# A change to a kernel

A Trainium2 kernel in Tile. Each change is traced through the code before it is run; then its result is given, and at the end why.

## The inputs

From the reference program:

~~~python
kernel_name = 'mk_prb_d4_jaxref_r8_2ae51d'
~~~

The reference program's inputs, by name, type and shape:

~~~text
L0_attn_x: float32 [16, 256, 128]
L0_attn_log_A: float32 [128, 64]
L0_attn_B_param: float32 [128, 64]
L0_attn_C_param: float32 [128, 64]
L0_attn_D_param: float32 [128]
L0_attn_log_dt: float32 [128]
L0_attn_ln_gamma: float32 [128]
L0_attn_ln_beta: float32 [128]
L0_attn_W_out: float32 [128, 128]
L0_attn_b_out: float32 [128]
L0_ffn_ln_scale: float32 [128]
L0_ffn_ln_bias: float32 [128]
L0_ffn_gate_w: float32 [8, 128]
L0_ffn_Wg: float32 [8, 128, 256]
L0_ffn_Wu: float32 [8, 128, 256]
L0_ffn_Wd: float32 [8, 256, 128]
L0_ffn_sWg: float32 [128, 256]
L0_ffn_sWu: float32 [128, 256]
L0_ffn_sWd: float32 [256, 128]
L1_attn_Wq: float32 [128, 128]
L1_attn_Wk: float32 [128, 128]
L1_attn_Wv: float32 [128, 128]
L1_attn_Wo: float32 [128, 128]
L1_attn_bo: float32 [128]
L1_ffn_w_gate: int32 [384, 128]
L1_ffn_w_up: int32 [384, 128]
L1_ffn_w_down: int32 [128, 384]
L2_attn_Wq: float32 [128, 128]
L2_attn_bq: float32 [128]
L2_attn_Wk: float32 [128, 128]
L2_attn_bk: float32 [128]
L2_attn_Wv: float32 [128, 128]
L2_attn_bv: float32 [128]
L2_attn_Wo: float32 [128, 128]
L2_attn_bo: float32 [128]
L2_ffn_w1_w: float32 [512, 128]
L2_ffn_w1_s: float32 [512]
L2_ffn_w2_w: float32 [512, 128]
L2_ffn_w2_s: float32 [512]
L2_ffn_h1_w: float32 [512, 512]
L2_ffn_h1_s: float32 [512]
L2_ffn_h2_w: float32 [512, 512]
L2_ffn_h2_s: float32 [512]
L2_ffn_w3_w: float32 [128, 512]
L2_ffn_w3_s: float32 [128]
L3_attn_Wq: float32 [128, 128]
L3_attn_Wk: float32 [128, 128]
L3_attn_Wv: float32 [128, 128]
L3_attn_Wo: float32 [128, 128]
L3_ffn_cn_w1: float32 [128, 128]
L3_ffn_cn_b1: float32 [128]
L3_ffn_cn_w2: float32 [128, 64]
L3_ffn_cn_b2: float32 [64]
L3_ffn_cn_w3: float32 [64, 32]
L3_ffn_cn_b3: float32 [32]
L3_ffn_cn_w4: float32 [32, 1]
L3_ffn_cn_b4: float32 [1]
L3_ffn_gc_w1: float32 [128, 64]
L3_ffn_gc_b1: float32 [64]
L3_ffn_gc_w2: float32 [64, 32]
L3_ffn_gc_b2: float32 [32]
L3_ffn_gc_w3: float32 [32, 1]
L3_ffn_gc_b3: float32 [1]
L3_ffn_adaptive_range: float32 [1]
~~~

## The kernel

This version passes the check below. Parts that the changes do not touch are left out, as marked.

~~~python
from contextlib import ExitStack, contextmanager
import numpy as np
import concourse.bass as bass
import concourse.tile as tile
from concourse import mybir
from concourse._compat import with_exitstack
F32 = mybir.dt.float32
BF16 = mybir.dt.bfloat16
I32 = mybir.dt.int32
AF = mybir.ActivationFunctionType
ALU = mybir.AluOpType
AX = mybir.AxisListType
PSUM = bass.MemoryType.PSUM
DRAM = bass.MemoryType.DRAM
P = 128
B, S, D = 16, 256, 128
NBLK = 8
NT = 4
E = 8
EPS = 1e-5
ISQ = float(1.0 / np.sqrt(8.0))
NEG = -1e30
HALVES = (range(0, 4), range(4, 8))
SLOTS = 256
TILES = B * S // SLOTS + E - 1
CONST = dict(ident=128, bones=128, twist=128, hmask=2, hone=2, pick=128, after=64, before=64)
CONST0 = dict(fine=16, coarse=16, rank=8, upper=128, fills=8, lower=64, tileno=TILES, rowno=1)
PK0 = dict(log_a=64, bpar=64, cpar=64, log_dt=64, dpar=32, lns=1, lnb=1, gate=8, gamma=1, beta=1, wout=128, bout=128)
PK1 = dict(wq=256, wk=256, wv=128, wo=128)
# ... lines 30 to 36 stand in the diff
    for name, n in spec.items():
        out[name] = slice(at, at + n)
        at += n
    return out, at
@with_exitstack
def program(ctx: ExitStack, tc: tile.TileContext, x, consts, consts0, rows, pk0, w0s, w0e, pk1, pk1i, pk2, pk3, out):
    nc = tc.nc
    cp = ctx.enter_context(tc.tile_pool(name="keep", bufs=1))
    dp = ctx.enter_context(tc.tile_pool(name="dram", bufs=1, space=DRAM))
    psum = {}
    def bank(name):
        return psum["now"].tile([P, 512], F32, tag="ps", name=name)
# ... lines 49 to 51 left out
    def banks(singles, pairs):
        with ExitStack() as st:
            tag = f"{len(psum)}_{singles}"
            psum["now"] = st.enter_context(
                tc.tile_pool(name=f"ps{tag}", bufs=singles, space=PSUM, reuse_waits="tile")
            )
            if pairs:
                psum["pairs"] = st.enter_context(
                    tc.tile_pool(name=f"pp{tag}", bufs=pairs, space=PSUM, reuse_waits="tile")
                )
            psum[tag] = True
            yield
    order = mybir.DependencyInfo(mybir.DependencyClass.NoSync, mybir.DependencyReason.DATA)
    def load(pool, src, spec, name, dt=F32, eng=None, behind=None):
# ... lines 66 to 68 left out
        if behind:
            tc.add_manual_dep(d.ins, behind.ins.name, order, reason="not ahead of it")
        return {k: t[:, s] for k, s in cols.items()}
    X = [cp.tile([P, NT, D], F32, tag=f"x{i}", name=f"x{i}") for i in range(NBLK)]
    xv = x.rearrange("(i n p) d -> i p n d", p=P, n=NT)
    ov = out.rearrange("(i n p) d -> i p n d", p=P, n=NT)
    xin = [nc.sync.dma_start(out=X[0], in_=xv[0])]
    early = ctx.enter_context(ExitStack())
    wp = early.enter_context(tc.tile_pool(name="l0w", bufs=1))
    W0 = load(wp, pk0, PK0, "pk0", eng=nc.scalar)
    W0.update(load(wp, consts0, CONST0, "consts0", eng=nc.scalar))
    C = load(cp, consts, CONST, "consts", eng=nc.scalar)
    for i in range(1, NBLK):
        xin.append(nc.sync.dma_start(out=X[i], in_=xv[i]))
    row = cp.tile([P, 2, D], F32, tag="row", name="row")
    ident = C["ident"]
# ... lines 85 to 87 left out
    xT = [cp.tile([P, 512], F32, tag=f"xT{i}", name=f"xT{i}") for i in range(NBLK)]
    def mm(o, l, r, start=True, stop=True):
        nc.tensor.matmul(o, l, r, start=start, stop=stop)
    def inv_std(pool, mv, n, name):
        v = pool.tile([P, n], F32, tag="rvar", name=f"v_{name}")
        r = pool.tile([P, n], F32, tag="rstd", name=name)
        nc.gpsimd.tensor_tensor(v, mv[:, :, 1], power[:, 0:n], ALU.add)
        nc.gpsimd.tensor_tensor(r, v, power[:, 16 : 16 + n], ALU.pow)
        return r
# ... lines 97 to 101 left out
        for _ in range(3):
# ... lines 103 to 106 left out
    def stats(pool, src, mv, name):
        st = pool.tile([P, NT, 6], F32, tag="bst", name=name)
        for t in range(NT):
            nc.vector.bn_stats(st[:, t, :], src[:, t, :])
            nc.vector.bn_aggr(mv[:, t, :], st[:, t, :])
    def normalise(dst, src, mv, r, at):
        for t in range(NT):
            nc.vector.tensor_scalar(
                dst[:, t, :], src[:, t, :], mv[:, at + t, 0:1], r[:, at + t : at + t + 1],
                ALU.subtract, ALU.mult,
            )
    def transpose4(src, name):
        ps = bank(name)
        for t in range(NT):
            nc.tensor.transpose(ps[:, t * P : (t + 1) * P], src[:, t, :], ident)
        return ps
    negm = []
    for n in range(2):
        t = cp.tile([P, 4, 2, 4, 2, 16], F32, tag=f"negm{n}", name=f"negm{n}")
        nc.gpsimd.memset(t, 0.0)
        negm.append(t)
    vals = []
    for n in range(2):
        t = cp.tile([P, 8, 8, 2, 16], F32, tag=f"vals{n}", name=f"vals{n}")
        nc.gpsimd.memset(t, 0.0)
        for j in range(2):
            nc.gpsimd.memset(t[64 * j : 64 * j + 64, :, :, j, 8:9], 1.0)
        vals.append(t)
    pick, after, before = (cp.tile([P, n], BF16, tag=k, name=k) for k, n in (("pick", 128), ("after", 64), ("before", 64)))
    def norm_steps(pool, blocks, layer, into=None):
        n = len(blocks) * NT
# ... lines 138 to 145 stand in the diff
            yield
            ps = transpose4(t, f"xnT{layer}_{i}")
            nc.scalar.copy(xT[i], ps)
            yield
    with early, banks(8, 0), tc.tile_pool(name="l0", bufs=2) as sp:
        shared = wp.tile([P, 6, 128], F32, tag="shared", name="shared")
        nc.sync.dma_start(out=shared.rearrange("p a b -> p (a b)"), in_=w0s)
        nc.sync.dma_start(out=row, in_=rows)
        W1 = load(cp, pk1, PK1, "pk1", eng=nc.sync)
        ones2 = wp.tile([P, P], F32, tag="ones2", name="ones2")
        nc.vector.memset(ones2, 1.0)
        sync = mybir.DependencyInfo(mybir.DependencyClass.Sync, mybir.DependencyReason.DATA)
        Z = wp.tile([P, 3, B, D], F32, tag="Z", name="Z")
# ... lines 159 to 161 left out
        for hf in range(2):
            XS.append(dp.tile([TILES * SLOTS, D], F32, tag=f"XS{hf}", name=f"XS{hf}"))
            YS.append(dp.tile([TILES * SLOTS, D], F32, tag=f"YS{hf}", name=f"YS{hf}"))
            flat = XS[hf].rearrange("(p n) d -> p n d", p=P)
            n = TILES * SLOTS // P
            fills.append([(flat[:, k : min(k + B, n), :], zero[:, 0 : min(B, n - k), :]) for k in range(0, n, B)])
        HN = NBLK // 2 * NT
        N = NBLK * NT
        scatters = [[], []]
        xn = [wp.tile([P, NT, D], F32, tag=f"xn{i}", name=f"xn{i}") for i in range(NBLK)]
        small = lambda name, hf, *shape: sp.tile([P, *shape], F32, tag=name, name=f"{name}_{hf}")
        V = nc.vector
        mvs, lgs = {}, {}
        def clear(hf):
            for o, i in fills[hf]:
                zeroed[hf].append(nc.sync.dma_start(out=o, in_=i))
        def spread(hf, ns):
            if hf not in mvs:
                mvs[hf] = small("mv0", hf, HN, 2)
            for n in ns:
                stats(sp, X[HALVES[hf][n]], mvs[hf][:, n * NT : (n + 1) * NT, :], f"st0_{hf}{n}")
        def scales(hf):
            mv = mvs[hf]
            v = small("rv0", hf, 2, HN)
            V.tensor_scalar(v[:, 0], mv[:, :, 1], EPS, None, ALU.add)
# ... lines 187 to 197 left out
        def plain(hf, n, by_act):
            i = HALVES[hf][n]
            mv, r, _, off, _, _ = mvs[hf]
# ... lines 201 to 234 left out
        slots = cp.tile([P, 2, 2, HN], I32, tag="slots", name="slots")
        top = [cp.tile([P, N], F32, tag=f"m{k}", name=f"m{k}") for k in range(2)]
        rows_of = wp.tile([P, 2, TILES], I32, tag="rows", name="rows")
        def route(hf):
# ... lines 239 to 241 left out
            wide = lambda a: a.unsqueeze(2).to_broadcast([P, HN, E])
# ... lines 243 to 295 left out
            base = full("base")
# ... lines 297 to 318 left out
        def scatter(hf, n, k):
# ... lines 320 to 325 left out
            for z in zeroed[hf]:
                tc.add_manual_dep(d.ins, z.ins.name, sync, reason="zeros before slots")
# ... lines 328 to 427 left out
        def again(i):
            return wp.tile([P, NT, D], F32, tag=f"xn{i}", name=f"xn1_{i}")
        def shared_expert(i):
# ... lines 431 to 441 left out
            xf = X[i].rearrange("p t d -> p (t d)")
            nc.vector.tensor_tensor(xf, xf, py, ALU.add)
        jobs = [(hf, j) for hf in range(2) for j in range(TILES)]
        live, experts = {}, {}
# ... lines 446 to 468 left out
        def turn_slots(k):
# ... lines 470 to 473 left out
            v["xT"] = sp.tile([P, SLOTS], F32, tag="xsT", name=f"xsT{k}", bufs=3)
# ... lines 475 to 509 left out
        def mixed(i):
            po = bank(f"po0_{i}")
            for t in range(NT):
                mm(po[:, t * P : (t + 1) * P], yT[:, t % 2, 2 * i + t // 2, :], mix, t == 0, t == NT - 1)
            xf = X[i].rearrange("p t d -> p (t d)")
# ... lines 515 to 522 left out
        with tc.manual_schedule(engines=ordered):
# ... lines 524 to 569 left out
        with tc.manual_schedule(engines=ordered):
# ... lines 571 to 589 left out
        with tc.manual_schedule(engines=ordered):
# ... lines 591 to 605 left out
        with tc.manual_schedule(engines=ordered | {mybir.EngineType.Pool}):
# ... lines 607 to 613 left out
            for k in range(NJ):
# ... lines 615 to 629 left out
                if 0 <= n < 12:
                    combine(0, n)
                    if n == 7:
                        norms.append(norm_steps(sp, (0, 1), 1, again))
                    if n == 11:
                        norms.append(norm_steps(sp, (2,), 1, again))
                if norms and next(norms[0], True):
                    norms.pop(0)
            for f in norms:
                for _ in f:
                    pass
        for k, t in (("pick", pick), ("after", after), ("before", before)):
            nc.vector.tensor_copy(t, C[k])
        left = [(0, n) for n in range(12, HN)] + [(1, n) for n in range(HN)]
        for hn in left[:6]:
            fetch_outputs(*hn)
        def rest():
            waiting = left[6:]
            for k in range(0, len(left), 2):
                for hn in left[k : k + 2]:
                    combine(*hn)
                    if waiting:
                        fetch_outputs(*waiting.pop(0))
                yield
                done = left[k + 1]
                if done[1] % NT == NT - 1:
                    yield from norm_steps(fp, (HALVES[done[0]][done[1] // NT],), 1)
    lp = ctx.enter_context(tc.tile_pool(name="late", bufs=1))
    W3 = load(lp, pk3, PK3, "pk3", eng=nc.sync, behind=stored)
    fp = ctx.enter_context(tc.tile_pool(name="work", bufs=2))
    until2 = ctx.enter_context(ExitStack())
    W2 = load(until2.enter_context(tc.tile_pool(name="late2", bufs=1)), pk2, PK2, "pk2", eng=nc.sync, behind=stored)
    def norm_half(blocks, layer, keep=None):
        mv = fp.tile([P, 4 * NT, 2], F32, tag="mv", name=f"mv{layer}_{blocks[0]}")
        for n, i in enumerate(blocks):
            stats(fp, X[i], mv[:, n * NT : (n + 1) * NT, :], f"st{layer}_{i}")
        r = inv_std(fp, mv, 4 * NT, f"r{layer}_{blocks[0]}")
        made = {}
        for n, i in enumerate(blocks):
            t = (keep or fp).tile([P, NT, D], F32, tag=f"xn{i}" if keep else "xn", name=f"xn{layer}_{i}")
            made[i] = t
            normalise(t, X[i], mv, r, n * NT)
# ... lines 672 to 678 stand in the diff
        def project(i):
            name = f"{layer}_{i}"
            t = blk[i] = dict(cx=ap_.tile([P, NT, D], F32, tag="cx", name=f"cx_{name}", bufs=3))
            for k in ("Qp", "Kp"):
                t[k] = ap_.tile([P, 2, 512], F32, tag=k, name=f"{k}_{name}")
            for k in ("Qm", "Km"):
                t[k] = ap_.tile([P, 2, 8, 2, 64], F32, tag=k, name=f"{k}_{name}")
            for T in range(2):
                ps = bank(f"pq{T}_{name}")
                mm(ps, w["wq"][:, T * P : (T + 1) * P], xT[i])
                nc.scalar.copy(t["Qp"][:, T, :], ps)
                for j in range(2):
                    nc.scalar.activation(t["Qm"][:, T, :, j, :], chunks(ps), AF.Copy, scale=C["hmask"][:, j : j + 1])
                yield
            for T in range(2):
                ps = bank(f"pk{T}_{name}")
                mm(ps, w["wk"][:, T * P : (T + 1) * P], xT[i])
                nc.scalar.copy(t["Kp"][:, T, :], ps)
                for j in range(2):
                    nc.vector.tensor_scalar(
                        t["Km"][:, T, :, j, :], chunks(t["Kp"][:, T, :]), C["hmask"][:, j : j + 1],
                        C["hone"][:, j : j + 1], ALU.mult, ALU.add,
                    )
                yield
            ps = bank(f"pv_{name}")
            for c in range(8):
                for j in range(2):
                    mm(
                        ps[64 * j : 64 * j + 64, c * 64 : (c + 1) * 64],
                        xT[i][:, c * 64 : (c + 1) * 64], w["wv"][:, 64 * j : 64 * j + 64],
                    )
            for j in range(2):
                r = slice(64 * j, 64 * j + 64)
                nc.scalar.copy(vals[i % 2][r, :, :, j, 0:8], ps[r].rearrange("p (c h k) -> p c h k", c=8, h=8))
            yield
        def score(tiles, lhs, rhs, parts, wide, cut, mask):
            for T in range(2):
                for c, at, k0, k1 in parts:
                    for g in range(4):
                        r = slice(32 * g, 32 * g + 32)
# ... lines 719 to 733 left out
        def maxima(i, bl, step):
# ... lines 735 to 744 left out
            wide = 128 if step == 2 else 256
# ... lines 746 to 778 left out
        def weights(i, bl, step):
# ... lines 780 to 786 left out
            wide = 128 if step == 2 else 256
            E = t["E", bl, step] = ap_.tile([P, 4, 2 * wide], F32, tag=f"E{step}", name=f"E{step}_{name}", bufs=1)
# ... lines 789 to 792 left out
            for n in range(2):
                nc.scalar.activation(E[:, 2 * n : 2 * n + 2, :], se[n][:, :, 0 : 2 * wide], AF.Exp, scale=ISQ)
                if late:
                    for _, at in parts:
                        d = E.rearrange("p g (t q) -> p g t q", t=2)[:, 2 * n : 2 * n + 2, :, at : at + 64]
                        for j in range(2):
                            r = slice(64 * j, 64 * j + 64)
                            nc.gpsimd.affine_select(
                                out=d[r], in_=d[r], pattern=[[0, 2], [0, 2], [1, 64]], compare_op=ALU.is_ge, fill=0.0,
                                base=0, channel_multiplier=-1,
                            )
        def context(i, bl):
            t, name = blk[i], f"{layer}_{i}_{bl}"
            ps = bank(f"av_{name}")
            for n, (c, step, at, wide) in enumerate(((0, 0, 0, 256), (1, 1, 64, 256), (3, 1, 0, 256), (2, 2, 0, 128))):
                nq = 256 - 64 * c
                for T in range(2):
                    for g in range(4):
                        mm(
                            ps[32 * g : 32 * g + 32, (T + 1) * S - nq : (T + 1) * S],
                            vals[i % 2][:, 4 * bl + c, 4 * T + g].rearrange("p j k -> p (j k)"),
                            t["E", bl, step][:, g, T * wide + at : T * wide + at + nq], n == 0 and T == 0, n == 3 and T == 1,
                        )
            cu = t["cu", bl] = ap_.tile([P, 2, S], F32, tag="cu", name=f"cu_{name}")
            nc.scalar.copy(cu, ps.rearrange("p (t q) -> p t q", t=2))
        def divide(i, bl):
            t, name = blk[i], f"{layer}_{i}_{bl}"
            ps = bank(f"cu_{name}")
            for c in range(2):
                for T in range(2):
                    nc.tensor.transpose(
                        ps[:, (2 * c + T) * P : (2 * c + T + 1) * P], t["cu", bl][:, T, c * P : (c + 1) * P], ident
                    )
            p3 = ps.rearrange("p (h k) -> p h k", k=16)
            rd = ap_.tile([P, 32, 1], F32, tag="rd", name=f"rd_{name}")
            nc.vector.reciprocal(rd, p3[:, :, 8:9])
            nc.vector.tensor_tensor(
                t["cx"][:, 2 * bl : 2 * bl + 2, :].rearrange("p c (h k) -> p (c h) k", k=8), p3[:, :, 0:8],
                rd.to_broadcast([P, 32, 8]), ALU.mult,
            )
        def turn(i):
            name = f"{layer}_{i}"
            ps = transpose4(blk[i]["cx"], f"cxT_{name}")
            cT[i] = kp_.tile([P, 512], F32, tag="cT", name=f"cT_{name}", bufs=keep)
            nc.scalar.copy(cT[i], ps)
        seqs = [(i, bl) for i in blocks for bl in range(2)]
# ... lines 839 to 844 stand in the diff
                now, last, old = (seqs[k] if 0 <= k < len(seqs) else None for k in (s, s - 1, s - 2))
                if now and now[1] == 0 and now[0] != blocks[-1]:
                    coming = project(blocks[blocks.index(now[0]) + 1])
                for step in range(3):
                    if now:
# ... lines 850 to 855 stand in the diff
                        if turns:
                            turn(turns.pop())
                    elif step > 0:
                        next(coming, None)
                    if dense:
                        dense(s, 2 * step, cT)
                    if last:
                        weights(*last, step)
                    if old and step == (1 if late else 0):
                        divide(*old)
                        if old[1] == 1:
                            turns.append(old[0])
                    if step == 0:
                        next(coming, None)
                    if dense:
                        dense(s, 2 * step + 1, cT)
                if now:
                    shift(*now)
                if s < 3:
                    next(beside, None)
                if dense:
                    dense(s, 6, cT)
            for i in turns:
                turn(i)
            if dense:
                dense(len(seqs) + 2, 6, cT)
        return cT
    with tc.tile_pool(name="l1w", bufs=1) as wp:
        I1 = load(wp, pk1i, PK1I, "pk1i", dt=I32)
# ... lines 885 to 890 left out
        def gate(i, c):
            ps = bank(f"g1_{i}_{c}")
            mm(ps, F1["gate"][:, c * P : (c + 1) * P], xT[i])
            t = hs[i, c] = wp.tile([P, 512], F32, tag="h", name=f"h1_{i}_{c}", bufs=4)
            nc.scalar.activation(t, ps, AF.Tanh, scale=0.5)
            hs[i, c] = (t, ps)
        def up(i, c):
            t, g = hs[i, c]
            nc.vector.scalar_tensor_tensor(t, t, 1.0, g, ALU.add, ALU.mult)
            ps = bank(f"u1_{i}_{c}")
            mm(ps, F1["up"][:, c * P : (c + 1) * P], xT[i])
            nc.vector.tensor_tensor(t, t, ps, ALU.mult)
            hs[i, c] = t
        def down(i, cT):
            po = bank(f"po1_{i}")
            for t in range(NT):
                ot, ts_ = po[:, t * P : (t + 1) * P], slice(t * P, (t + 1) * P)
                for c in range(3):
                    mm(ot, hs[i, c][:, ts_], F1["down"][:, c * P : (c + 1) * P], c == 0, False)
                mm(ot, cT[i][:, ts_], W1["wo"], False, True)
            xf = X[i].rearrange("p t d -> p (t d)")
            nc.vector.tensor_tensor(xf, xf, po, ALU.add)
            nc.vector.tensor_tensor(X[i], X[i], row[:, 0].unsqueeze(1).to_broadcast([P, NT, D]), ALU.add)
        def dense(s, gap, cT):
            i, odd = s // 2 - 1, s % 2
            if s == 2 and gap == 0:
                whole()
            if 0 <= i < NBLK and (gap, odd) in ((2, 0), (2, 1)):
                gate(i, odd)
            if 0 <= i < NBLK and (gap, odd) in ((3, 0), (3, 1)):
                up(i, odd)
                if odd:
                    gate(i, 2)
            if 0 <= i < NBLK and (gap, odd) == (6, 1):
                up(i, 2)
            if (gap, odd) == (6, 0) and i >= 1:
# ... lines 927 to 939 stand in the diff
            w3, W2["w3"].rearrange("p (c o) -> p c o", c=4), W2["s3"].unsqueeze(1).to_broadcast([P, 4, 128]), ALU.mult
        )
        def window(i):
            qkv = []
            for n in ("q", "k", "v"):
                ps = bank(f"p{n}2_{i}")
                mm(ps, W2["w" + n], xT[i])
                t = sp.tile([P, 2, S], F32, tag=n + "2", name=f"{n}2_{i}")
                nc.scalar.activation(t.rearrange("p b s -> p (b s)"), ps, AF.Identity, bias=W2["b" + n])
                qkv.append(t)
            yield
            q, k, v = qkv
            sc = []
            for j in range(3):
                pr = sp.tile([P, 2, S], F32, tag="pr2", name=f"pr2_{i}_{j}", bufs=3)
                nc.gpsimd.tensor_tensor(pr[:, :, j:], q[:, :, j:], k[:, :, 0 : S - j], ALU.mult)
                ps = bank(f"s2_{i}_{j}").rearrange("p (b s) -> p b s", b=2)
                for b in range(2):
                    mm(ps[:, b, j:], C["bones"], pr[:, b, j:])
                sc.append(ps)
            m = sp.tile([P, 2, S], F32, tag="m2", name=f"m2_{i}")
# ... lines 961 to 963 left out
            den = sp.tile([P, 2, S], F32, tag="den2", name=f"den2_{i}")
            y = sp.tile([P, 2, S], F32, tag="y2", name=f"y2_{i}")
            for j in range(3):
                e = den if j == 0 else sp.tile([P, 2, S], F32, tag="e2", name=f"e2_{i}_{j}")
                nc.vector.tensor_tensor(e[:, :, j:], sc[j][:, :, j:], m[:, :, j:], ALU.subtract)
                nc.scalar.activation(e[:, :, j:], e[:, :, j:], AF.Exp, scale=ISQ)
                if j == 0:
                    nc.gpsimd.tensor_tensor(y, e, v, ALU.mult)
                else:
                    ev = sp.tile([P, 2, S], F32, tag="ev2", name=f"ev2_{i}_{j}")
                    nc.gpsimd.tensor_tensor(ev[:, :, j:], e[:, :, j:], v[:, :, 0 : S - j], ALU.mult)
                    nc.vector.tensor_tensor(y[:, :, j:], y[:, :, j:], ev[:, :, j:], ALU.add)
                    nc.vector.tensor_tensor(den[:, :, j:], den[:, :, j:], e[:, :, j:], ALU.add)
            nc.vector.reciprocal(den, den)
# ... lines 978 to 992 stand in the diff
                    mm(pb, W2["w2"][:, c * P : (c + 1) * P], xT[i])
                    nc.scalar.activation(h0[:, c, :], pa, AF.Silu, scale=W2["s1"][:, c : c + 1])
                    nc.vector.scalar_tensor_tensor(
                        h0[:, c, :], pb, W2["s2"][:, c : c + 1], h0[:, c, :], ALU.mult, ALU.mult
                    )
                yT = next(steps)
                prev = h0
# ... lines 1000 to 1011 stand in the diff
                nc.vector.tensor_tensor(X[i], X[i], row[:, 1].unsqueeze(1).to_broadcast([P, NT, D]), ALU.add)
                for t in range(NT):
                    ot, ts_ = po[:, t * P : (t + 1) * P], slice(t * P, (t + 1) * P)
                    mm(ot, yT[:, ts_], W2["wo"], True, False)
                    for c in range(4):
                        mm(ot, prev[:, c, ts_], w3[:, c, :], False, c == 3)
# ... lines 1018 to 1211 stand in the diff
    for name, a in parts.items():
        a = np.asarray(a)
        out[: a.shape[0], cols[name]] = a
    return out
def constants():
    i = np.arange(P)
    twist = np.zeros((P, P), np.float32)
    for to, of, sign in ((0, 64, 1), (32, 96, -1), (64, 0, -1), (96, 32, 1)):
        twist[of + np.arange(32), to + np.arange(32)] = sign
    slot, odd = i % 16, (i // 16) % 2
    own = odd[:, None] == np.arange(2)[None, :]
    return pack(CONST, dict(
        ident=np.eye(P),
        bones=(i[:, None] // 8 == i[None, :] // 8),
        twist=twist,
# ... lines 1227 to 1229 left out
        after=np.where(np.arange(64)[None, :] > (i % 64)[:, None], NEG, 0.0),
        before=np.where(np.arange(64)[None, :] < (i % 64)[:, None], NEG, 0.0),
    )), pack(CONST0, dict(
        fine=np.broadcast_to(15 - np.arange(16), (P, 16)),
        coarse=np.broadcast_to(240 - 16 * np.arange(16), (P, 16)),
        rank=np.broadcast_to(8 - np.arange(8), (P, 8)),
        upper=i[:, None] < i[None, :],
        fills=np.broadcast_to(SLOTS * np.arange(8), (P, 8)),
        lower=np.broadcast_to((np.arange(E)[None, :] < np.arange(E)[:, None]).reshape(1, -1), (P, E * E)),
        tileno=np.broadcast_to(np.arange(TILES), (P, TILES)),
        rowno=i[:, None],
    ))
def per_partition(v, rows=P):
    return np.asarray(v).reshape(-1, rows).T
def across(v, n=P):
    v = np.asarray(v).reshape(1, -1)
    return np.broadcast_to(v, (n, v.shape[1]))
def chunked(w):
    w = np.asarray(w)
    return w.reshape(-1, P, w.shape[1]).transpose(1, 0, 2).reshape(P, -1)
def paired(w):
    return np.asarray(w).reshape(P, 8, 2, 8).transpose(0, 2, 1, 3).reshape(P, 128)
def states(a):
    return np.asarray(a).reshape(2, 64, 64).transpose(0, 2, 1).reshape(P, 64)
def direct(d):
    out = np.zeros((4, 32, 2, 16), np.float32)
    out[:, 15] = np.asarray(d).reshape(2, 16, 4).transpose(2, 0, 1)
    return out.reshape(P, 32)
def headed(w):
# ... lines 1259 to 1269 stand in the diff
    a1 = {k[8:]: a for k, a in v.items() if k.startswith("L1_attn_")}
    f1 = {k[7:]: a for k, a in v.items() if k.startswith("L1_ffn_")}
    a2 = {k[8:]: a for k, a in v.items() if k.startswith("L2_attn_")}
    f2 = {k[7:]: a for k, a in v.items() if k.startswith("L2_ffn_")}
    a3 = {k[8:]: a for k, a in v.items() if k.startswith("L3_attn_")}
    f3 = {k[7:]: a for k, a in v.items() if k.startswith("L3_ffn_")}
    ex = np.zeros((P, E + 1, 6, 128), np.float32)
    for e in range(E + 1):
        g, u, d = (f0["sWg"], f0["sWu"], f0["sWd"]) if e == 0 else (f0["Wg"][e - 1], f0["Wu"][e - 1], f0["Wd"][e - 1])
        ex[:, e, 0:2] = np.asarray(g).reshape(P, 2, 128)
        ex[:, e, 2:4] = np.asarray(u).reshape(P, 2, 128)
        ex[:, e, 4:6] = np.asarray(d).reshape(2, P, 128).transpose(1, 0, 2)
    rows = np.stack([across(b) for b in (a1["bo"], a2["bo"])], 1)
    col = lambda b: np.asarray(b).reshape(-1, 1)
    consts, consts0 = constants()
    return {
        "x": np.asarray(a0["x"]).reshape(B * S, D),
# ... lines 1287 to 1289 left out
        "pk0": pack(PK0, dict(
            log_a=states(a0["log_A"]), bpar=states(a0["B_param"]), cpar=states(a0["C_param"]),
            log_dt=states(np.broadcast_to(col(a0["log_dt"]), (P, 64))), dpar=direct(a0["D_param"]), lns=col(f0["ln_scale"]), lnb=col(f0["ln_bias"]), gate=np.asarray(f0["gate_w"]).T,
            gamma=col(a0["ln_gamma"]), beta=col(a0["ln_beta"]), wout=np.asarray(a0["W_out"]).T,
            bout=across(a0["b_out"]),
        )),
        "w0s": ex[:, 0].reshape(P, -1),
        "w0e": ex[:, 1:].transpose(1, 0, 2, 3).reshape(E * P, -1),
        "pk1": pack(PK1, dict(wq=headed(a1["Wq"]), wk=headed(a1["Wk"]), wv=paired(a1["Wv"]), wo=a1["Wo"])),
        "pk1i": pack(PK1I, dict(
            gate=np.asarray(f1["w_gate"]).T, up=np.asarray(f1["w_up"]).T, down=chunked(np.asarray(f1["w_down"]).T),
        ), np.int32),
        "pk2": pack(PK2, dict(
            wq=np.asarray(a2["Wq"]).T, wk=np.asarray(a2["Wk"]).T, wv=np.asarray(a2["Wv"]).T, wo=np.asarray(a2["Wo"]).T,
            bq=col(a2["bq"]), bk=col(a2["bk"]), bv=col(a2["bv"]),
            s1=per_partition(f2["w1_s"]), s2=per_partition(f2["w2_s"]), t1=per_partition(f2["h1_s"]),
            t2=per_partition(f2["h2_s"]), s3=across(f2["w3_s"]),
            w1=np.asarray(f2["w1_w"]).T, w2=np.asarray(f2["w2_w"]).T,
            h1=chunked(np.asarray(f2["h1_w"]).T), h2=chunked(np.asarray(f2["h2_w"]).T), w3=chunked(np.asarray(f2["w3_w"]).T),
        )),
        "pk3": pack(PK3, dict(
# ... lines 1311 to 1317 stand in the diff
        )),
    }
def kernel(**inputs):
    import concourse.bacc as bacc
    from concourse.bass_utils import run_bass_kernel_spmd
    nc = bacc.Bacc("TRN2", target_bir_lowering=False, num_devices=1)
    arrays, args = {}, []
    for name, a in layout(inputs).items():
        a = np.ascontiguousarray(a)
        arrays[f"in_{name}"] = a
        args.append(nc.dram_tensor(f"in_{name}", a.shape, mybir.dt.from_np(a.dtype), kind="ExternalInput").ap())
    args.append(nc.dram_tensor("out_0", (B * S, D), F32, kind="ExternalOutput").ap())
# ... lines 1330 to 1332 left out
    return r.results[0]["out_0"].reshape(B, S, D)
~~~

## The check

Each version is built for the chip and then run in the instruction-level simulator with its race detector on. The run must end, and the outputs must be finite and agree with the reference within bounds. A version can fail by a data race, a semaphore race, a deadlock, NaN or inf, wrong values, a read of memory that it has not written, or a refusal by the build. The simulator fills memory that was never written with NaN and refuses most reads of bytes that still belong to an earlier tile. Tile gives a tile its slot at its first write; tiles of one tag take their slots in the order in which the code first writes them, while other ready work may be reordered; a deadlock over slots is found when the kernel is built.

## Change 1, to the kernel above

~~~diff
--- before.py
+++ after.py
@@ -30,7 +30,7 @@
 PK1I = dict(gate=384, up=384, down=384)
 PK2 = dict(wq=128, wk=128, wv=128, wo=128, bq=1, bk=1, bv=1, s1=4, s2=4, t1=4, t2=4, s3=128,
            w1=512, w2=512, h1=2048, h2=2048, w3=512)
-PK3 = dict(wq=256, wk=256, wv=128, wo=128, c1=128, c2=64, c3=32, c4=128, cd=4, g1=64, g2=32, g3=128,
+PK3 = dict(wq=256, wk=256, wv=128, wo=128, c1=128, c2=64, c3=32, c4=128, g1=64, g2=32, g3=128,
            cb1=1, cb2=1, cb3=1, cb4=1, gb1=1, gb2=1, gb3=1, ar=1)
 def columns(spec):
     at, out = 0, {}
@@ -138,8 +138,9 @@
         mv = pool.tile([P, n, 2], F32, tag="mvs", name=f"mv{layer}_{blocks[0]}")
         for k, i in enumerate(blocks):
             stats(pool, X[i], mv[:, k * NT : (k + 1) * NT, :], f"st{layer}_{i}")
-            yield
-        r = inv_std(pool, mv, n, f"r{layer}_{blocks[0]}")
+            if i == blocks[-1]:
+                r = inv_std(pool, mv, n, f"r{layer}_{blocks[0]}")
+            yield
         for k, i in enumerate(blocks):
             t = into(i) if into else pool.tile([P, NT, D], F32, tag="xn", name=f"xn{layer}_{i}")
             normalise(t, X[i], mv, r, k * NT)
@@ -672,7 +673,7 @@
             ps = transpose4(t, f"xnT{layer}_{i}")
             nc.scalar.copy(xT[i], ps)
         return made
-    def attention(ap_, kp_, blocks, w, layer, beside=iter(()), dense=None, keep=NBLK):
+    def attention(ap_, kp_, blocks, w, layer, beside=iter(()), dense=None, keep=2, early=()):
         cT, blk = {}, {}
         chunks = lambda a: a.rearrange("p (c k) -> p c k", c=8)
         halves = lambda a: a.rearrange("p (t c) -> p t c", t=2)
@@ -839,6 +840,8 @@
         with tc.manual_schedule(engines={mybir.EngineType.PE, mybir.EngineType.Activation, mybir.EngineType.DVE}):
             for _ in project(blocks[0]):
                 pass
+            for _ in early:
+                pass
             coming = iter(())
             turns = []
             for s in range(len(seqs) + 2):
@@ -850,6 +853,8 @@
                         maxima(*now, step)
                     if step < 2:
                         next(beside, None)
+                    if dense and step == 0:
+                        dense(s, -1, cT)
                     if step == 0 and old:
                         context(*old)
                     if step == 2 and s % 2 == 0:
@@ -927,13 +932,84 @@
                 down(i - 1, cT)
         with banks(2, 3), tc.tile_pool(name="l1a", bufs=2) as sp:
             attention(sp, wp, range(NBLK), W1, 1, rest(), dense, 2)
-    xn3p = ctx.enter_context(tc.tile_pool(name="l3n", bufs=1, side="right"))
-    xn3 = {}
-    def kept(i):
-        t = xn3[i] = (xn3p if i in HALVES[0] else fp).tile(
-            [P, NT, D], F32, tag=f"xn{i}" if i in HALVES[0] else "xn", name=f"xn3_{i}"
-        )
-        return t
+    np_ = ctx.enter_context(tc.tile_pool(name="net", bufs=1, side="right"))
+    hb4, hg3, c2, ar2 = (np_.tile([P, 1], F32, tag=k, name=k) for k in ("hb4", "hg3", "c2", "ar2"))
+    for t, k, f in ((hb4, "cb4", 0.5), (hg3, "gb3", 0.5), (c2, "ar", 0.3), (ar2, "ar", 2.0)):
+        nc.vector.tensor_scalar(t, W3[k], f, None, ALU.mult)
+    coupled = {}
+    def coupling(p, keep):
+        two = (2 * p, 2 * p + 1)
+        base = np_.tile([P, 4], F32, tag=f"base{p}", name=f"base{p}")
+        gx = np_.tile([P, 4], F32, tag="gx", name=f"gx{p}")
+        for cyc in range(3):
+            x = xT if cyc == 0 else coupled
+            h1 = []
+            for i in two:
+                ps = bank(f"c1_{i}_{cyc}")
+                mm(ps, W3["c1"], x[i])
+                h1.append(np_.tile([P, 512], F32, tag="c1", name=f"c1_{i}_{cyc}", bufs=2))
+                nc.scalar.activation(h1[-1], ps, AF.Gelu, bias=W3["cb1"])
+            if cyc == 0:
+                for n, i in enumerate(two):
+                    nc.vector.tensor_reduce(
+                        gx[:, 2 * n : 2 * n + 2], xT[i].rearrange("p (b s) -> p b s", b=2), AX.X, ALU.add
+                    )
+                nc.vector.tensor_scalar(gx, gx, 1.0 / S, None, ALU.mult)
+            yield
+            ps = bank(f"c2_{p}_{cyc}")
+            for n in range(2):
+                mm(ps[64 * n : 64 * n + 64], W3["c2"], h1[n])
+            h2 = np_.tile([P, 512], F32, tag="c2", name=f"c2_{p}_{cyc}")
+            nc.scalar.activation(h2, ps, AF.Gelu, bias=W3["cb2"])
+            if cyc == 0:
+                ps = bank(f"gc1_{p}")
+                mm(ps[0:64, 0:4], W3["g1"], gx)
+                g1 = np_.tile([64, 4], F32, tag="g1", name=f"g1_{p}")
+                nc.scalar.activation(g1, ps[0:64, 0:4], AF.Gelu, bias=W3["gb1"][0:64])
+            yield
+            ps = bank(f"c3_{p}_{cyc}")
+            for n in range(2):
+                r = slice(64 * n, 64 * n + 64)
+                mm(ps[32 * n : 32 * n + 32], W3["c3"][r], h2[r])
+            h3 = np_.tile([64, 512], F32, tag="c3", name=f"c3_{p}_{cyc}")
+            nc.scalar.activation(h3, ps[0:64], AF.Gelu, bias=W3["cb3"][0:64])
+            if cyc == 0:
+                ps = bank(f"gc2_{p}")
+                mm(ps[0:32, 0:4], W3["g2"][0:64], g1)
+                g2 = np_.tile([32, 4], F32, tag="g2", name=f"g2_{p}")
+                nc.scalar.activation(g2, ps[0:32, 0:4], AF.Gelu, bias=W3["gb2"][0:32])
+            yield
+            cs = []
+            for n, i in enumerate(two):
+                r = slice(32 * n, 32 * n + 32)
+                ps = bank(f"c4_{i}_{cyc}")
+                mm(ps, W3["c4"][r], h3[r])
+                c = np_.tile([P, 2, S], F32, tag="c4", name=f"c4_{i}_{cyc}", bufs=2)
+                nc.scalar.activation(c.rearrange("p b s -> p (b s)"), ps, AF.Tanh, bias=hb4, scale=0.5)
+                cs.append(c)
+            if cyc == 0:
+                ps = bank(f"gc3_{p}")
+                mm(ps[:, 0:4], W3["g3"][0:32], g2)
+                nc.scalar.activation(base, ps[:, 0:4], AF.Tanh, bias=hg3, scale=0.5)
+                nc.vector.tensor_scalar(base, base, 0.35, 0.35 + 0.15 - 0.5, ALU.mult, ALU.add)
+                nc.vector.tensor_scalar(base, base, ar2, 0.1, ALU.mult, ALU.add)
+            yield
+            for n, i in enumerate(two):
+                c = cs[n]
+                ps = bank(f"tw_{i}_{cyc}")
+                mm(ps, C["twist"], x[i])
+                for b in range(2):
+                    k = 2 * n + b
+                    nc.vector.tensor_scalar(c[:, b], c[:, b], c2, base[:, k : k + 1], ALU.mult, ALU.add)
+                c = c.rearrange("p b s -> p (b s)")
+                nc.vector.tensor_tensor(c, c, ps, ALU.mult)
+                if cyc == 0:
+                    y = keep.tile([P, 512], F32, tag=f"y{i}", name=f"y{i}")
+                else:
+                    y = coupled[i]
+                nc.vector.tensor_tensor(y, x[i], c, ALU.add)
+                coupled[i] = y
+            yield
     with banks(8, 0), tc.tile_pool(name="l2w", bufs=1) as wp, tc.tile_pool(name="l2", bufs=2) as sp:
         w3 = wp.tile([P, 4, 128], F32, tag="w3s", name="w3s")
         nc.vector.tensor_tensor(
@@ -978,15 +1054,17 @@
             yT = sp.tile([P, 512], F32, tag="yT2", name=f"yT2_{i}")
             nc.vector.tensor_tensor(yT, y.rearrange("p b s -> p (b s)"), den.rearrange("p b s -> p (b s)"), ALU.mult)
             yield yT
-        ahead = iter(())
+        ahead, net = iter(()), iter(())
         for blocks in HALVES:
             norm_half(blocks, 2)
             for i in blocks:
                 if i > 0:
-                    ahead = norm_steps(fp, (i - 1,), 3, kept)
+                    ahead = norm_steps(fp, (i - 1,), 3)
+                if i in (5, 7, 9):
+                    net = coupling((i - 5) // 2, np_)
                 steps = window(i)
                 next(steps)
-                h0 = sp.tile([P, 4, 512], F32, tag="h0", name=f"h0_{i}")
+                h0 = sp.tile([P, 4, 512], F32, tag="hid", name=f"h0_{i}", bufs=4)
                 for c in range(4):
                     pa, pb = bank(f"a2_{i}_{c}"), bank(f"b2_{i}_{c}")
                     mm(pa, W2["w1"][:, c * P : (c + 1) * P], xT[i])
@@ -1000,12 +1078,14 @@
                 for wn, sn in (("h1", "t1"), ("h2", "t2")):
                     for _ in range(2):
                         next(ahead, None)
-                    hn = sp.tile([P, 4, 512], F32, tag=wn, name=f"{wn}_{i}")
+                    hn = sp.tile([P, 4, 512], F32, tag="hid", name=f"{wn}_{i}", bufs=4)
                     wv = W2[wn].rearrange("p (c o) -> p c o", c=4)
                     for c in range(4):
                         ps = bank(f"{wn}_{i}_{c}")
                         for kc in range(4):
                             mm(ps, wv[:, kc, c * P : (c + 1) * P], prev[:, kc, :], kc == 0, kc == 3)
+                            if kc == 3 or kc == 1 and i == NBLK - 1:
+                                next(net, None)
                         nc.scalar.activation(hn[:, c, :], ps, AF.Gelu, scale=W2[sn][:, c : c + 1])
                     prev = hn
                 po = bank(f"po2_{i}")
@@ -1018,194 +1098,30 @@
                 xf = X[i].rearrange("p t d -> p (t d)")
                 nc.vector.tensor_tensor(xf, xf, po, ALU.add)
     until2.close()
-    with tc.tile_pool(name="l3w", bufs=1) as wp:
-        hb4 = wp.tile([P, 1], F32, tag="hb4", name="hb4")
-        nc.vector.tensor_scalar(hb4, W3["cb4"], 0.5, None, ALU.mult)
-        hg3 = wp.tile([P, 1], F32, tag="hg3", name="hg3")
-        nc.vector.tensor_scalar(hg3, W3["gb3"], 0.5, None, ALU.mult)
-        c2 = wp.tile([P, 1], F32, tag="c2", name="c2")
-        nc.vector.tensor_scalar(c2, W3["ar"], 0.3, None, ALU.mult)
-        ar2 = wp.tile([P, 1], F32, tag="ar2", name="ar2")
-        nc.vector.tensor_scalar(ar2, W3["ar"], 2.0, None, ALU.mult)
-        with banks(2, 3), tc.tile_pool(name="l3a", bufs=2) as sp:
-            gx = wp.tile([P, B], F32, tag="gx", name="gx")
-            def means():
-                yield from norm_steps(fp, (NBLK - 1,), 3, kept)
-                for i in range(NBLK):
-                    nc.vector.tensor_reduce(
-                        gx[:, 2 * i : 2 * i + 2], xT[i].rearrange("p (b s) -> p b s", b=2), AX.X, ALU.add
-                    )
-                    yield
-                nc.vector.tensor_scalar(gx, gx, 1.0 / S, None, ALU.mult)
-                yield
-            cTs = attention(sp, wp, range(NBLK), W3, 3, means())
-        with banks(4, 0), tc.tile_pool(name="l3t", bufs=4, space=PSUM, reuse_waits="tile") as tp, \
-                tc.tile_pool(name="l3", bufs=2, reuse_waits="tile") as sp:
-            base = wp.tile([P, B], F32, tag="base", name="base")
-            def context_net():
-                ps = bank("gc1")
-                mm(ps[0:64, 0:B], W3["g1"], gx)
-                g1 = sp.tile([64, B], F32, tag="g1", name="g1")
-                nc.scalar.activation(g1, ps[0:64, 0:B], AF.Gelu, bias=W3["gb1"][0:64])
-                ps = bank("gc2")
-                mm(ps[0:32, 0:B], W3["g2"][0:64], g1)
-                g2 = sp.tile([32, B], F32, tag="g2", name="g2")
-                nc.scalar.activation(g2, ps[0:32, 0:B], AF.Gelu, bias=W3["gb2"][0:32])
-                ps = bank("gc3")
-                mm(ps[:, 0:B], W3["g3"][0:32], g2)
-                nc.scalar.activation(base, ps[:, 0:B], AF.Tanh, bias=hg3, scale=0.5)
-                nc.vector.tensor_scalar(base, base, 0.35, 0.35 + 0.15 - 0.5, ALU.mult, ALU.add)
-                nc.vector.tensor_scalar(base, base, ar2, 0.1, ALU.mult, ALU.add)
-            h1, h2, h3, tws, olds = {}, {}, {}, {}, {}
-            turn = [None, None]
-            def first(hf, cyc, ns):
-                for n in ns:
-                    i = HALVES[hf][n]
-                    ps = bank(f"c1_{i}_{cyc}")
-                    mm(ps, W3["c1"], xT[i])
-                    h1[i] = sp.tile([P, 512], F32, tag="c1", name=f"c1_{i}_{cyc}", bufs=8)
-                    nc.scalar.activation(h1[i], ps, AF.Gelu, bias=W3["cb1"])
-            def second(hf, cyc):
-                for p in range(2):
-                    ps = bank(f"c2_{hf}{p}_{cyc}")
-                    for n in range(2):
-                        mm(ps[64 * n : 64 * n + 64], W3["c2"], h1[HALVES[hf][2 * p + n]])
-                    h2[hf, p] = sp.tile([P, 512], F32, tag="c2", name=f"c2_{hf}{p}_{cyc}", bufs=4)
-                    nc.scalar.activation(h2[hf, p], ps, AF.Gelu, bias=W3["cb2"])
-            def third(hf, cyc):
-                ps = bank(f"c3_{hf}_{cyc}")
-                for n in range(4):
-                    r = slice(64 * (n % 2), 64 * (n % 2) + 64)
-                    mm(ps[32 * n : 32 * n + 32], W3["c3"][r], h2[hf, n // 2][r])
-                h3[hf] = sp.tile([P, 512], F32, tag="c3", name=f"c3_{hf}_{cyc}", bufs=3)
-                nc.scalar.activation(h3[hf], ps, AF.Gelu, bias=W3["cb3"])
-            def columns_of(hf, cyc):
-                ps = bank(f"cd_{hf}_{cyc}")
-                for t in range(NT):
-                    mm(ps[:, 4 * t : 4 * t + 4], h3[hf][:, t * P : (t + 1) * P], W3["cd"])
-                c = sp.tile([P, 2, 2, 4], F32, tag="cc", name=f"cc_{hf}_{cyc}", bufs=4)
-                nc.scalar.activation(c.rearrange("p b t n -> p (b t n)"), ps[:, 0:16], AF.Tanh, bias=hb4, scale=0.5)
-                of = base[:, 8 * hf : 8 * hf + 8].rearrange("p (n b) -> p b n", b=2)
-                V = nc.vector
-                for b in range(2):
-                    V.scalar_tensor_tensor(
-                        c[:, b], c[:, b], c2, of[:, b].unsqueeze(1).to_broadcast([P, 2, 4]), ALU.mult, ALU.add
-                    )
-                if cyc == 0 or hf == 1:
-                    turn[hf] = (None, c)
-                    return
-                a, b = (sp.tile([P, 2, 2, 4], F32, tag=k, name=f"{k}_{hf}_{cyc}", bufs=4) for k in "ab")
-                pa, pb = turn[hf]
-                V.tensor_tensor(a, pb, c, ALU.mult)
-                if pa is None:
-                    V.tensor_scalar(a, a, -1.0, 1.0, ALU.mult, ALU.add)
-                    V.tensor_tensor(b, pb, c, ALU.add)
-                else:
-                    V.tensor_tensor(a, pa, a, ALU.subtract)
-                    V.tensor_tensor(b, pa, c, ALU.mult)
-                    V.tensor_tensor(b, b, pb, ALU.add)
-                turn[hf] = (a, b)
-            def twists(hf, cyc):
-                for n, i in enumerate(HALVES[hf]):
-                    ps = tws[i] = tp.tile([P, 512], F32, tag="tw", name=f"tw_{i}_{cyc}")
-                    mm(ps, C["twist"], xT[i])
-                    for b in range(2):
-                        v = slice(b * S, (b + 1) * S)
-                        nc.vector.scalar_tensor_tensor(
-                            xT[i][:, v], ps[:, v], base[:, 2 * i + b : 2 * i + b + 1], xT[i][:, v], ALU.mult, ALU.add
-                        )
-            def fourth(hf, cyc):
-                for n, i in enumerate(HALVES[hf]):
-                    r = slice(32 * n, 32 * n + 32)
-                    ps = bank(f"c4_{i}_{cyc}")
-                    mm(ps, W3["c4"][r], h3[hf][r])
-                    c = sp.tile([P, 512], F32, tag="c4", name=f"c4_{i}_{cyc}", bufs=4)
-                    nc.scalar.activation(c, ps, AF.Tanh, bias=hb4, scale=0.5)
-                    nc.vector.scalar_tensor_tensor(c, c, c2, tws[i], ALU.mult, ALU.mult)
-                    (nc.gpsimd, nc.vector)[n % 2].tensor_tensor(xT[i], xT[i], c, ALU.add)
-            def attended(hf):
-                for i in HALVES[hf]:
-                    po = tp.tile([P, 512], F32, tag="tw", name=f"po3_{i}")
-                    for t in range(NT):
-                        ts_ = slice(t * P, (t + 1) * P)
-                        mm(po[:, ts_], cTs[i][:, ts_], W3["wo"], True, hf == 0)
-                        if hf == 1:
-                            mm(po[:, ts_], xT[i][:, ts_], ident, False, True)
-                    xf = X[i].rearrange("p t d -> p (t d)")
-                    nc.vector.tensor_tensor(xf, xf, po, ALU.add)
-            col = lambda v, n: v.rearrange("p b t n -> p (b t) n")[:, :, n]
-            def finish_first():
-                a, b = turn[0]
-                nb = sp.tile([P, 2, 2, 4], F32, tag="nb", name="nb")
-                nc.vector.tensor_scalar(nb, b, -1.0, None, ALU.mult)
-                for n, i in enumerate(HALVES[0]):
-                    x, y = X[i], xn3[i]
-                    wide = lambda v, k: col(v, n).unsqueeze(2).to_broadcast([P, NT, k])
-                    quarter = lambda v, k: v[:, :, 32 * k : 32 * k + 32]
-                    m = sp.tile([P, NT, D], F32, tag="m", name=f"m_{i}", bufs=4)
-                    for k, of, v in ((0, 2, b), (1, 3, nb), (2, 0, nb), (3, 1, b)):
-                        nc.gpsimd.tensor_tensor(quarter(m, k), quarter(y, of), wide(v, 32), ALU.mult)
-                    nc.gpsimd.tensor_tensor(y, y, wide(a, D), ALU.mult)
-                    nc.vector.tensor_tensor(x, x, y, ALU.add)
-                    nc.vector.tensor_tensor(x, x, m, ALU.add)
-                    nc.sync.dma_start(out=ov[i], in_=x)
-            last = {}
-            def turn_second():
-                for i in HALVES[1]:
-                    ps = last[i] = tp.tile([P, 512], F32, tag="tw", name=f"tx3_{i}")
-                    for t in range(NT):
-                        mm(ps[:, t * P : (t + 1) * P], xT[i][:, t * P : (t + 1) * P], C["twist"])
-            def finish_second():
-                for n, i in enumerate(HALVES[1]):
-                    x = X[i]
-                    for t in range(NT):
-                        nc.vector.scalar_tensor_tensor(
-                            x[:, t], last[i][:, t * P : (t + 1) * P], col(turn[1][1], n)[:, t : t + 1], x[:, t],
-                            ALU.mult, ALU.add,
-                        )
-                    nc.sync.dma_start(out=ov[i], in_=x)
-            engines = {mybir.EngineType.PE, mybir.EngineType.Activation, mybir.EngineType.DVE, mybir.EngineType.Pool}
-            with tc.manual_schedule(engines=engines):
-                first(0, 0, range(0, 2))
-                context_net()
-                first(0, 0, range(2, 4))
-                attended(0)
-                second(0, 0)
-                twists(0, 0)
-                first(1, 0, range(0, 2))
-                third(0, 0)
-                first(1, 0, range(2, 4))
-                fourth(0, 0)
-                second(1, 0)
-                columns_of(0, 0)
-                twists(1, 0)
-                for cyc in (1, 2):
-                    first(0, cyc, range(0, 2))
-                    third(1, cyc - 1)
-                    first(0, cyc, range(2, 4))
-                    fourth(1, cyc - 1)
-                    second(0, cyc)
-                    columns_of(1, cyc - 1)
-                    if cyc == 1:
-                        twists(0, cyc)
-                    else:
-                        attended(1)
-                    first(1, cyc, range(0, 2))
-                    third(0, cyc)
-                    first(1, cyc, range(2, 4))
-                    if cyc == 1:
-                        fourth(0, cyc)
-                        second(1, cyc)
-                        columns_of(0, cyc)
-                        twists(1, cyc)
-                    else:
-                        columns_of(0, cyc)
-                        second(1, cyc)
-                        finish_first()
-                turn_second()
-                third(1, 2)
-                columns_of(1, 2)
-                finish_second()
+    with banks(2, 3), tc.tile_pool(name="l3w", bufs=1) as wp, tc.tile_pool(name="l3a", bufs=2) as sp:
+        net = iter([0 for q in (2,3) for _ in [0]])
+        def mk():
+            for q in (2,3):
+                yield from coupling(q, wp)
+        net = mk()
+        def output(i, cT):
+            po = bank(f"po3_{i}")
+            for t in range(NT):
+                ts_ = slice(t * P, (t + 1) * P)
+                mm(po[:, ts_], cT[i][:, ts_], W3["wo"], True, False)
+                mm(po[:, ts_], coupled[i][:, ts_], ident, False, True)
+            xf = X[i].rearrange("p t d -> p (t d)")
+            nc.vector.tensor_tensor(xf, xf, po, ALU.add)
+            nc.sync.dma_start(out=ov[i], in_=X[i])
+        def between(s, gap, cT):
+            if s < 3:
+                for _ in range(2):
+                    next(net, None)
+            if gap == 2 and s % 2 == 1 and s >= 5:
+                output((s - 5) // 2, cT)
+            if s == 2 * NBLK + 2:
+                output(NBLK - 1, cT)
+        attention(sp, wp, range(NBLK), W3, 3, dense=between, early=norm_steps(fp, (NBLK - 1,), 3))
 def pack(spec, parts, dtype=np.float32):
     cols, n = columns(spec)
     out = np.zeros((P, n), dtype)
@@ -1259,11 +1175,6 @@
     out = np.zeros((P, 16, 16), np.float32)
     out[:, :, 0:8] = np.asarray(w).reshape(P, 16, 8)
     return out.reshape(P, 256)
-def apart(w):
-    out = np.zeros((4, 32, 4), np.float32)
-    for j in range(4):
-        out[j, :, j] = np.asarray(w).reshape(32)
-    return out.reshape(P, 4)
 def layout(v):
     a0 = {k[8:]: a for k, a in v.items() if k.startswith("L0_attn_")}
     f0 = {k[7:]: a for k, a in v.items() if k.startswith("L0_ffn_")}
@@ -1311,7 +1222,7 @@
             wq=headed(np.asarray(a3["Wq"]).T), wk=headed(np.asarray(a3["Wk"]).T), wv=paired(np.asarray(a3["Wv"]).T),
             wo=np.asarray(a3["Wo"]).T,
             c1=f3["cn_w1"], c2=f3["cn_w2"], c3=np.tile(np.asarray(f3["cn_w3"]), (2, 1)),
-            c4=np.tile(np.broadcast_to(np.asarray(f3["cn_w4"]), (32, P)), (4, 1)), cd=apart(f3["cn_w4"]),
+            c4=np.tile(np.broadcast_to(np.asarray(f3["cn_w4"]), (32, P)), (4, 1)),
             g1=f3["gc_w1"], g2=f3["gc_w2"], g3=np.broadcast_to(np.asarray(f3["gc_w3"]), (32, P)),
             cb1=col(f3["cn_b1"]), cb2=np.tile(col(f3["cn_b2"]), (2, 1)), cb3=np.tile(col(f3["cn_b3"]), (4, 1)), cb4=across(f3["cn_b4"]),
             gb1=col(f3["gc_b1"]), gb2=col(f3["gc_b2"]), gb3=across(f3["gc_b3"]), ar=across(f3["adaptive_range"]),
~~~

### Trace

1. Hunks in order.
- PK3 loses `cd`; `apart` and its pack entry go too.
- `norm_steps`: `inv_std` moves before the last stats yield; tags `rvar`, `rstd`.
- `attention`: `keep` default 8 to 2 (tag `cT`), new `early`.
- `early` is drained after `project(blocks[0])`.
- New call `dense(s, -1, cT)` at step 0.
- Pool `l3n` is replaced by pool `net` (right side); generator `coupling(p, keep)` with tags `base{p}`, `gx`, `c1`, `c2`, `g1`, `c3`, `g2`, `c4`, `y{i}`, banks of tag `ps`.
- Layer 2: `net` starts at i = 5, 7; `ahead` writes `fp` tag `xn`.
- `h0`, `h1`, `h2` share tag `hid`, bufs=4; `next(net)` sits inside the matmul loop.
- The layer 3 tail is replaced by `between`, `output`, `mk`, under `banks(2, 3)`.

2. `norm_steps` yield count. One block gives stats plus `inv_std`, yield; normalise, yield; transpose and copy, yield. That is three yields, as before. Layer 2 calls `next(ahead)` four times per block, so `xT[i-1]` is rewritten for layer 3 during block i. `r` is bound at the last block, before its use.

3. Layer 1 `dense` with gap -1. No `(gap, odd)` test matches -1, and `whole()` needs `gap == 0`. Nothing is emitted.

4. Tag `c2` in pool `net`. The constants line is `np_.tile([P, 1], F32, tag=k, name=k) for k in ("hb4", "hg3", "c2", "ar2")`. Inside `coupling`: `h2 = np_.tile([P, 512], F32, tag="c2", name=f"c2_{p}_{cyc}")`. The pool is `bufs=1` and neither call overrides it. Before the change the constant lived in `l3w` and `h2` in `l3` with bufs=4, two different pools. Now both share one slot, sized to 2 KiB per partition.

5. Does the constant leave its slot in time? First-write order of the tag: `c2` by `tensor_scalar(t, W3[k], f, ...)`, then `c2_0_0` by `activation(h2, ps, AF.Gelu, ...)`. The slot passes on only after every reader of the constant has finished. Its readers are `tensor_scalar(c[:, b], c[:, b], c2, base[...], ...)` in segment 5 of every cycle of every p. The first such reader, p = 0, cyc = 0, needs:
- `c` from the Tanh of bank `c4_0_0`;
- that bank from `mm(ps, W3["c4"][r], h3[r])`;
- `h3` from bank `c3_0_0`, written by `mm(..., W3["c3"][r], h2[r])`;
- `h2`, which needs the slot the constant holds.

The chain closes on itself: the `h2` write waits for the constant's release, the release waits for a reader, and the reader waits for `h2`. No ordering of ready work breaks it. It is a deadlock over slots.

6. Is that code reached? `net = coupling(0, np_)` is set at i = 5. `next(net)` fires at `kc == 3`, four times per weight and two weights, so 8 steps at i = 5 and 8 at i = 6. One coupling has 5 yields × 3 cycles = 15. Step 2 writes `h2` and step 5 reads the constant, both at i = 5. The cycle is traced in full.

7. Remaining step counts. Coupling 0 gets 16 steps for 15 yields and finishes at i = 6. At i = 7, `kc == 3 or (kc == 1 and i == 7)` gives 2 × 4 × 2 = 16 steps for coupling 1, which also finishes. In layer 3, `between` takes 2 steps per call for s < 3. Calls per s are gaps -1, 0 to 5 and 6, which is 8 calls, so 16 steps per s and 48 in all against 30 needed. `coupled[4..7]` are complete during s = 1.

8. Are the `xT` inputs of the right layer? Coupling 0 reads `xT[0]`, `xT[1]`, renormalised at i = 1, 2. Coupling 1 at i = 7 reads `xT[2]`, `xT[3]`, renormalised at i = 3, 4. `norm_half` of the second half writes `xT[4..7]` only. In layer 3, `xT[6]` comes from i = 7, and `xT[7]` from `early`, drained before s = 0. `X[7]` is final by then.

9. Tag `hid`, bufs=4. Each block makes three tiles, each last read by the next stage. Tile n+4 waits on tile n, whose readers are traced earlier. No cycle arises. Size is 4 × 8 KiB = 32 KiB against 3 × 2 × 8 = 48 KiB before.

10. `output` indices and `cT` with two slots. `divide(*old)` for (i, 1) runs at s = 2i+3, which is odd. `turn` needs `step == 2 and s % 2 == 0`, so s = 2i+4. `output((s-5)//2)` runs at s = 2i+5, gap 2, after it. Block 0: turn at 4, output at 5. Block 3: turn at 10, output at 11. The loop ends at s = 17, which outputs block 6. Block 7 is turned after the loop and `dense(18, 6)` matches `2 * NBLK + 2`. `cT[i+2]` is written at s = 2i+8, after the output at 2i+5 has read `cT[i]`.

11. Bank `po3`. Per column block t, a start matmul is followed by an accumulating one. The Trainium skill, "PSUM — Partial Sum Buffer", states that a first matmul clears the written-bits of the bank but keeps the data, and that matmuls complete in program order. Block t is complete before block t+1 clears the bits, so the sums hold.

12. Bank `c3_{p}_{cyc}`. The two matmuls read partitions 0 to 63 and 64 to 127, so they are different row tiles, and write partitions 0 to 31 and 32 to 63 of one bank. The same page reports collisions for row tiles within one bank and quadrant, while quoting a vendor warning for the whole bank. These writes lie in different quadrants, so a conflict is possible at most, and only at run time.

13. Singles with `banks(2, 3)`. Each coupling bank is written and evacuated inside one segment. In segment 5 `tw` is read by the Vector multiply before the next `bank` call. `maxima`, `score` and `shift` are largely left out, so whether they hold a single bank across a gap is not decided here.

14. Other tags in `net`. `gx`, `g1`, `g2`, `c3` have one slot and readers in the following segment. `c1` and `c4` hold two tiles in two slots. `base{p}` and `y{i}` are unique. None is shared with a long-lived constant, since `hb4`, `hg3`, `ar2` appear once. Space: `net` is about 20 KiB and replaces the 8 KiB `l3n`, and `wp` drops from 16 KiB of `cT` to 4 KiB plus 8 KiB of `y`. The full total cannot be formed from the printed lines.

15. Weighing. The `c2` slot cycle of steps 4 to 6 is certain on every schedule and is met at build time, before any simulation. A lack of space in layer 2 or 3 is only possible, as is the bank conflict of step 12, which could show only in a run. The build is expected to stop with a deadlock on tag `c2` of pool `net`.

Verdict before the run: it deadlocks (chance of passing: 3 in 100).

### Result

The version deadlocked.

~~~text
DeadlockException: Deadlock detected!
Tile c2_0_0_8163 (needed by I-8164, InstActivation from kernel.py::963) is waiting for a slot of tag 'c2' of pool 'net' (bufs=1); all of that tag's slots are held by c2_6996.
If the tiles on a line above must be live at the same time, raise bufs= for their tag or give some of them another tag.
  line 1241, in kernel: with tile.TileContext(nc) as tc:
~~~

## Trying a fix

Steps 4 to 6 of the trace found this fault. The message's `c2_0_0_8163`, needed by the activation I-8164, is `h2` for p = 0 and cyc = 0. The holder `c2_6996` is the [P, 1] constant, and `net` has bufs=1. `h2` needs its own tag.

~~~diff
--- before.py
+++ after.py
@@ -960,5 +960,5 @@
             for n in range(2):
                 mm(ps[64 * n : 64 * n + 64], W3["c2"], h1[n])
-            h2 = np_.tile([P, 512], F32, tag="c2", name=f"c2_{p}_{cyc}")
+            h2 = np_.tile([P, 512], F32, tag="h2", name=f"h2_{p}_{cyc}")
             nc.scalar.activation(h2, ps, AF.Gelu, bias=W3["cb2"])
             if cyc == 0:
~~~

The constant keeps its slot for all couplings, while `h2` rotates through one slot whose readers are the two `c3` matmuls of the next segment. The extra tag costs one small padded slot. No other tag in `net` mixes a constant with a rotating tile. What remains is the layer 3 space total, and a bank that left-out lines may hold across a `between` call with two singles; layer 1 already holds a gate bank that way, so passing is likely. Chance of passing: 86 in 100.

The patched version passed the check.

The run confirms the cause and that the space and the single banks suffice in the simulator; it was not run on a chip. The patch cures the fault, adds no ordering and gives up no part of the change. It adds one tag to `net`. Giving the [P, 1] constant a tag of its own would serve as well, and no other printed tag in `net` needs mending.

## Why change 1 failed

The rule that decides is Tile's: tiles of one tag in a pool share that tag's `bufs` slots, and a slot passes on only after the last use of the tile in it. The message bears this out by naming the constant as the holder. Before the change the same two tags stood in different pools, `l3w` for the constant and `l3` with `bufs=4` for the hidden layer, so they never shared a slot.

On a chip. The build stops while the instructions are being ordered, so no program exists and nothing reaches a chip.

The trace in hindsight. Steps 4 and 5 decided it, with the pool, tag and pair of tiles that the message names; step 6 showed that the lines are reached at i = 5. Their deciding claims hold.

Step 13 rested on left-out lines of `maxima`, `score` and `shift`, and step 14 could not form the space total. The patched version was built and passed, so both the single banks and the space suffice for it. It also keeps the `c3_{p}_{cyc}` matmuls of step 12 and the layer 3 stepping of step 7. The simulator reported no conflict in those matmuls, which settles nothing beyond the simulator.

To carry over. When a change moves tiles from several pools into one, list every tag of the merged pool, including tags made from a loop variable, and look for repeats. When every slot of a tag is held by tiles whose last uses depend on a later tile of that tag, the build deadlocks. Here one long-lived constant held the only slot.
